# A change to a kernel

A Trainium2 kernel in Tile. Each change is traced through the code before it is run; then its result is given, and at the end why.

## The inputs

The reference program's inputs, by name, type and shape:

~~~text
L0_attn_x: float32 [2, 1024, 512]
L0_attn_Wq: float32 [512, 512]
L0_attn_bq: float32 [512]
L0_attn_Wk: float32 [128, 512]
L0_attn_bk: float32 [128]
L0_attn_Wv: float32 [128, 512]
L0_attn_bv: float32 [128]
L0_attn_Wo: float32 [512, 512]
L0_attn_bo: float32 [512]
L0_ffn_gate_w: float32 [1408, 512]
L0_ffn_up_w: float32 [1408, 512]
L0_ffn_down_w: float32 [512, 1408]
L0_ffn_gate_s: float32 [1408]
L0_ffn_up_s: float32 [1408]
L0_ffn_down_s: float32 [512]
~~~

## The kernel

This version passes the check below.

~~~python
import math
import concourse.bass as bass
import concourse.tile as tile
from concourse import mybir
from concourse.masks import make_identity
F32 = mybir.dt.float32
AF = mybir.ActivationFunctionType
ALU = mybir.AluOpType
AX = mybir.AxisListType
PSUM = bass.MemoryType.PSUM
P = 128
B, T, D = 2, 1024, 512
HQ, HKV, HD = 32, 8, 16
G = HQ // HKV
E = 32
INTER = 1408
NT = T // P
NC = D // P
NF = INTER // P
W = D + 2 * HKV * HD
QK = D + HKV * HD
KV = D + HKV * HD
HALF = 512
NH = T // HALF
TH = HALF // P
SCALE = 1.0 / math.sqrt(HD)
EPS = 1e-5
TB = 512
NB = B * T // TB
TBT = TB // P
def attn_ffn_kernel(tc, x, wqkv, bqkv, wo, bo, rope, wg, wu, wd, gs, us, ds, out):
    nc = tc.nc
    def pool(name, bufs=1, **kw):
        return tc.alloc_tile_pool(name=name, bufs=bufs, **kw)
    base = pool("base")
    ident = base.tile([P, P], F32, name="ident")
    make_identity(nc, ident)
    epst = base.tile([P, 1], F32, name="epst")
    nc.vector.memset(epst, EPS)
    xr = []
    for b in range(B):
        xr_b = base.tile([P, NT, D], F32, name=f"xr{b}")
        xr.append(xr_b)
    dsb = base.tile([P, D], F32, name="dsb")
    gst = base.tile([P, NF], F32, name="gst")
    ust = base.tile([P, NF], F32, name="ust")
    ap1 = pool("ap1")
    ap2 = pool("ap2", 2)
    ap3 = pool("ap3", 3)
    qp1 = pool("qp1", side="right")
    qp2 = pool("qp2", 2, side="right")
    ps_a = pool("ps_a", 2, space=PSUM)
    ps_b = pool("ps_b", 2, space=PSUM)
    ps_v = pool("ps_v", 1, space=PSUM)
    ps_t = pool("ps_t", 1, space=PSUM)
    def load_x(b, t0, t1):
        nc.sync.dma_start(
            out=xr[b][:, t0:t1, :],
            in_=x[b, t0 * P : t1 * P, :].rearrange("(t p) d -> p t d", p=P),
        )
    wqkv_sb = qp1.tile([P, NC, W], F32, name="wqkv_sb")
    bqkv_sb = qp1.tile([P, W], F32, name="bqkv_sb")
    rope_sb = qp1.tile([P, NT, 2, HD], F32, name="rope_sb")
    rows = qp1.tile([P, NT, W], F32, name="rows")
    wo_sb = ap1.tile([P, NC, D], F32, name="wo_sb")
    bo_sb = ap1.tile([P, D], F32, name="bo_sb")
    load_x(0, 0, 1)
    for c in range(NC):
        nc.sync.dma_start(out=wqkv_sb[:, c, :], in_=wqkv[:, c, :])
    nc.sync.dma_start(out=bqkv_sb, in_=bqkv.to_broadcast([P, W]))
    nc.sync.dma_start(out=rope_sb, in_=rope)
    load_x(0, 1, 4)
    load_x(0, 4, 8)
    load_x(1, 0, 4)
    load_x(1, 4, 8)
    nc.sync.dma_start(out=wo_sb, in_=wo)
    nc.sync.dma_start(out=bo_sb, in_=bo.to_broadcast([P, D]))
    nc.sync.dma_start(out=dsb, in_=ds.to_broadcast([P, D]))
    nc.sync.dma_start(out=gst, in_=gs)
    nc.sync.dma_start(out=ust, in_=us)
    ka = ap1.tile([P, NT, G, E], F32, name="ka")
    nc.gpsimd.memset(ka, 1.0)
    qas, vas = [], []
    for i in range(2):
        qa = ap1.tile([P, NT, G, E], F32, name=f"qa{i}")
        nc.gpsimd.memset(qa, 0.0)
        qas.append(qa)
    for i in range(3):
        va = ap1.tile([P, NT, E], F32, name=f"va{i}")
        nc.gpsimd.memset(va, 1.0)
        vas.append(va)
    def transposed(src, dst):
        pt = ps_t.tile([P, 4, P], F32, tag="pt", name="pt")
        for c in range(4):
            nc.tensor.transpose(pt[:, c, :], src(c), ident)
        nc.scalar.copy(dst, pt)
    def qkv(b, t):
        xT = qp2.tile([P, NC, P], F32, tag="xT", name="xT")
        transposed(lambda c: xr[b][:, t, c * P : (c + 1) * P], xT)
        pq = ps_b.tile([P, 2, HALF], F32, tag="pb", name="pq")
        pq = pq.rearrange("p a n -> p (a n)")
        for n0, n1 in ((0, D), (D, W)):
            for c in range(NC):
                nc.tensor.matmul(
                    pq[:, n0:n1], xT[:, c, :], wqkv_sb[:, c, n0:n1], start=c == 0, stop=c == NC - 1
                )
        raw = qp2.tile([P, W], F32, tag="raw", name="raw")
        nc.vector.tensor_tensor(raw, pq[:, 0:W], bqkv_sb, ALU.add)
        nh = HQ + HKV
        heads = raw[:, 0:QK].rearrange("p (h d) -> p h d", d=HD)
        r1 = qp2.tile([P, nh, HD], F32, tag="r1", name="r1")
        r2 = qp2.tile([P, nh, HD], F32, tag="r2", name="r2")
        h2 = HD // 2
        nc.gpsimd.tensor_tensor(
            r1, heads, rope_sb[:, t, 0:1, :].to_broadcast([P, nh, HD]), ALU.mult
        )
        for to, fr in ((0, h2), (h2, 0)):
            nc.gpsimd.tensor_tensor(
                r2[:, :, to : to + h2],
                heads[:, :, fr : fr + h2],
                rope_sb[:, t, 1:2, to : to + h2].to_broadcast([P, nh, h2]),
                ALU.mult,
            )
        nc.vector.tensor_tensor(
            rows[:, t, 0:QK], r1.rearrange("p h d -> p (h d)"), r2.rearrange("p h d -> p (h d)"), ALU.add
        )
        nc.gpsimd.tensor_copy(rows[:, t, KV:W], raw[:, KV:W])
    units = [(b, g) for b in range(B) for g in range(HKV)]
    KT, QT, QBT, MX = {}, {}, {}, {}
    def prep_copies(u):
        g = units[u][1]
        nc.gpsimd.tensor_copy(
            ka[:, :, :, 0:HD],
            rows[:, :, D + g * HD : D + (g + 1) * HD].unsqueeze(2).to_broadcast([P, NT, G, HD]),
        )
        nc.gpsimd.tensor_copy(
            qas[u % 2][:, :, :, 0:HD],
            rows[:, :, g * G * HD : (g + 1) * G * HD].rearrange("p t (j d) -> p t j d", d=HD),
        )
        nc.gpsimd.tensor_copy(vas[u % 3][:, :, 0:HD], rows[:, :, KV + g * HD : KV + (g + 1) * HD])
        KT[u] = ap3.tile([P, T], F32, tag="KT", name=f"KT{u}")
        QT[u] = ap2.tile([P, T], F32, tag="QT", name=f"QT{u}")
    def turned(rows_of, to, half):
        transposed(
            lambda c: rows_of[:, half * TH + c, :, :].rearrange("p j e -> p (j e)"),
            to[:, half * HALF : (half + 1) * HALF].rearrange("p (c n) -> p c n", n=P),
        )
    def prep_turn(u, half):
        turned(ka, KT[u], half)
        turned(qas[u % 2], QT[u], half)
    def max_step(u, t, half, heads):
        if u not in MX:
            MX[u] = ap2.tile([P, NT, G, NH], F32, tag="mx", name=f"mx{u}")
        for j in heads:
            pa = ps_a.tile([P, HALF], F32, tag="pa", name="pa")
            nc.tensor.matmul(
                pa,
                QT[u][j * E : j * E + HD, t * P : (t + 1) * P],
                KT[u][j * E : j * E + HD, half * HALF : (half + 1) * HALF],
                start=True,
                stop=True,
            )
            nc.vector.tensor_reduce(MX[u][:, t, j, half : half + 1], pa, AX.X, ALU.max)
    def max_done(u, half):
        if half == 0:
            QBT[u] = ap2.tile([P, T], F32, tag="QBT", name=f"QBT{u}")
        ts = slice(half * TH, (half + 1) * TH)
        nc.vector.tensor_reduce(
            qas[u % 2][:, ts, :, HD], MX[u][:, ts, :, :], AX.X, ALU.max, negate=True
        )
        turned(qas[u % 2], QBT[u], half)
    def exp_step(u, qh, kc, pair, prob):
        pb = ps_b.tile([P, 2, HALF], F32, tag="pb", name="pb")
        for i in range(2):
            r = slice((2 * pair + i) * E, (2 * pair + i) * E + HD + 1)
            nc.tensor.matmul(
                pb[:, i, :],
                KT[u][r, kc * P : (kc + 1) * P],
                QBT[u][r, qh * HALF : (qh + 1) * HALF],
                start=True,
                stop=True,
            )
        nc.scalar.activation(prob[:, 2 * pair : 2 * pair + 2, :], pb, AF.Exp, scale=SCALE)
    def av_step(u, pv, kc, prob):
        for j in range(G):
            nc.tensor.matmul(
                pv[j * E : (j + 1) * E, :],
                vas[u % 3][:, kc, :],
                prob[:, j, :],
                start=kc == 0,
                stop=kc == NT - 1,
            )
    ATT = {}
    def normalise(u, qh, pv):
        b, g = units[u]
        if b not in ATT:
            ATT[b] = ap1.tile([P, NT, D], F32, tag="att", name=f"att{b}")
        o = ap2.tile([P, HALF], F32, tag="o", name="o")
        nc.vector.tensor_copy(o, pv)
        pt = ps_t.tile([P, TH, P], F32, tag="pt", name="pt")
        for c in range(TH):
            nc.tensor.transpose(pt[:, c, :], o[:, c * P : (c + 1) * P], ident)
        pt = pt.rearrange("p c (j e) -> p c j e", e=E)
        rec = ap2.tile([P, TH, G], F32, tag="rec", name="rec")
        nc.vector.reciprocal(rec, pt[:, :, :, HD])
        nc.vector.tensor_tensor(
            ATT[b][:, qh * TH : (qh + 1) * TH, g * G * HD : (g + 1) * G * HD].rearrange(
                "p c (j d) -> p c j d", d=HD
            ),
            pt[:, :, :, 0:HD],
            rec.unsqueeze(3).to_broadcast([P, TH, G, HD]),
            ALU.mult,
        )
    def stats(mv_t, row, p):
        st = p.tile([P, 6], F32, tag="st", name="st")
        nc.vector.bn_stats(st, row)
        nc.vector.bn_aggr(mv_t, st)
    def rstd(mv, p, n):
        sd = p.tile([P, n], F32, tag="sd", name="sd")
        nc.scalar.activation(sd, mv[:, :, 1], AF.Sqrt, bias=epst)
        rs = p.tile([P, n], F32, tag="rs", name="rs")
        nc.vector.reciprocal(rs, sd)
        return rs
    MV = {}
    def residual_bias(b):
        nc.gpsimd.tensor_tensor(
            xr[b], xr[b], bo_sb.unsqueeze(1).to_broadcast([P, NT, D]), ALU.add
        )
    def project(b, t):
        if b not in MV:
            MV[b] = ap2.tile([P, NT, 2], F32, tag="mv", name=f"mv{b}")
        attT = ap2.tile([P, NC, P], F32, tag="attT", name="attT")
        transposed(lambda c: ATT[b][:, t, c * P : (c + 1) * P], attT)
        py = ps_a.tile([P, D], F32, tag="pa", name="py")
        for c in range(NC):
            nc.tensor.matmul(py, attT[:, c, :], wo_sb[:, c, :], start=c == 0, stop=c == NC - 1)
        nc.vector.tensor_tensor(xr[b][:, t, :], py, xr[b][:, t, :], ALU.add)
        stats(MV[b][:, t, :], xr[b][:, t, :], ap2)
    def norm1(b):
        rs = rstd(MV[b], ap2, NT)
        for t in range(NT):
            nc.vector.tensor_scalar(
                xr[b][:, t, :],
                xr[b][:, t, :],
                MV[b][:, t, 0:1],
                rs[:, t : t + 1],
                ALU.subtract,
                ALU.mult,
            )
    def max_part(u, s):
        return [lambda hs=hs: max_step(u, s // NH, s % NH, hs) for hs in ((0, 1), (2, 3))]
    n_units = len(units)
    n_steps = NH * NT
    for t in range(NT):
        qkv(0, t)
    residual_bias(0)
    for u in (0, 1):
        prep_copies(u)
        for half in range(NH):
            prep_turn(u, half)
        if u == 0:
            for s in range(n_steps):
                for f in max_part(0, s):
                    f()
            max_done(0, 0)
    fp = wg_sb = wu_sb = None
    for u in range(n_units):
        b, g = units[u]
        for s in range(n_steps):
            qh, kc = divmod(s, NT)
            if kc == 0:
                pv = ps_v.tile([P, HALF], F32, tag="pv", name="pv")
                late = None
            beside = max_part(u + 1, s) if u + 1 < n_units else [lambda: None] * 2
            prob = ap2.tile([P, G, HALF], F32, tag="prob", name="prob")
            for pair in range(2):
                exp_step(u, qh, kc, pair, prob)
                beside[pair]()
            if late is not None:
                av_step(u, pv, *late)
            late = (kc, prob)
            if kc == NT - 1:
                av_step(u, pv, *late)
                normalise(u, qh, pv)
            if s == 1:
                max_done(u, 1)
            if s == NT and u + 1 < n_units:
                max_done(u + 1, 0)
            if g == HKV - 2 and b + 1 < B and 1 < s <= NT + 1:
                qkv(b + 1, s - 2)
                if s == NT + 1:
                    residual_bias(b + 1)
            if u + 2 < n_units:
                if s == NT + 2:
                    prep_copies(u + 2)
                if s in (NT + 3, NT + 5):
                    prep_turn(u + 2, (s - NT - 3) // 2)
            if g == 0 and b > 0 and s < NT - 1:
                project(b - 1, s)
                if s == NT - 2:
                    project(b - 1, NT - 1)
                    norm1(b - 1)
        if u == n_units - 3:
            qp2.release()
            qp1.release()
            fp = pool("fp", side="right")
            wg_sb = fp.tile([P, NC, INTER], F32, name="wg_sb")
            wu_sb = fp.tile([P, NC, INTER], F32, name="wu_sb")
            for c in range(NC):
                nc.sync.dma_start(out=wg_sb[:, c, :], in_=wg[:, c, :])
                nc.sync.dma_start(out=wu_sb[:, c, :], in_=wu[:, c, :])
    for t in range(NT):
        project(B - 1, t)
    norm1(B - 1)
    for p in (ps_t, ps_v, ps_b, ps_a, ap3, ap2, ap1):
        p.release()
    fp1 = pool("fp1")
    fp2 = pool("fp2", 2)
    ps_g = pool("ps_g", 2, space=PSUM)
    ps_u = pool("ps_u", 2, space=PSUM)
    ps_d = pool("ps_d", 2, space=PSUM)
    ps_x = pool("ps_x", 2, space=PSUM)
    wd_sb = fp1.tile([P, NF, D], F32, name="wd_sb")
    nc.sync.dma_start(out=wd_sb, in_=wd)
    def tokens(n, t):
        i = n * TBT + t
        return xr[i // NT][:, i % NT, :]
    def ffn_in(n):
        x1T = fp2.tile([P, NC, TB], F32, tag="x1T", name="x1T")
        for t in range(TBT):
            px = ps_x.tile([P, NC, P], F32, tag="px", name="px")
            for c in range(NC):
                nc.tensor.transpose(px[:, c, :], tokens(n, t)[:, c * P : (c + 1) * P], ident)
            nc.vector.tensor_copy(x1T[:, :, t * P : (t + 1) * P], px)
        return x1T
    def ffn_hidden(x1T, h, f):
        pg = ps_g.tile([P, TB], F32, tag="pg", name="pg")
        pu = ps_u.tile([P, TB], F32, tag="pu", name="pu")
        for w, p in ((wg_sb, pg), (wu_sb, pu)):
            for c in range(NC):
                nc.tensor.matmul(
                    p, w[:, c, f * P : (f + 1) * P], x1T[:, c, :], start=c == 0, stop=c == NC - 1
                )
        sg = fp2.tile([P, TB], F32, tag="sg", name="sg")
        nc.scalar.activation(sg, pg, AF.Sigmoid, scale=gst[:, f : f + 1])
        gg = fp2.tile([P, TB], F32, tag="gg", name="gg")
        nc.vector.scalar_tensor_tensor(gg, pg, gst[:, f : f + 1], sg, ALU.mult, ALU.mult)
        nc.vector.scalar_tensor_tensor(h[:, f, :], pu, ust[:, f : f + 1], gg, ALU.mult, ALU.mult)
    def ffn_out(n, h):
        mv = fp2.tile([P, TBT, 2], F32, tag="mv2", name="mv2")
        for t in range(TBT):
            pd = ps_d.tile([P, D], F32, tag="pd", name="pd")
            for f in range(NF):
                nc.tensor.matmul(
                    pd, h[:, f, t * P : (t + 1) * P], wd_sb[:, f, :], start=f == 0, stop=f == NF - 1
                )
            y = fp2.tile([P, D], F32, tag="y", name="y")
            nc.vector.tensor_tensor(y, pd, dsb, ALU.mult)
            nc.vector.tensor_tensor(tokens(n, t), y, tokens(n, t), ALU.add)
            stats(mv[:, t, :], tokens(n, t), fp2)
        rs = rstd(mv, fp2, TBT)
        for t in range(TBT):
            yo = fp2.tile([P, D], F32, tag="yo", name="yo")
            nc.vector.tensor_scalar(
                yo, tokens(n, t), mv[:, t, 0:1], rs[:, t : t + 1], ALU.subtract, ALU.mult
            )
            i = n * TBT + t
            nc.sync.dma_start(out=out[i // NT, (i % NT) * P : (i % NT + 1) * P, :], in_=yo)
    before = None
    x1T = ffn_in(0)
    for n in range(NB):
        h = fp2.tile([P, NF, TB], F32, tag="h", name="h")
        for f in range(NF):
            ffn_hidden(x1T, h, f)
            if f == 1 and before is not None:
                ffn_out(*before)
        before = (n, h)
        if n + 1 < NB:
            x1T = ffn_in(n + 1)
    ffn_out(*before)
    for p in (ps_x, ps_d, ps_u, ps_g, fp2, fp1, fp, base):
        p.release()
def _laid_out(i):
    import numpy as np
    def chunks(w):
        wt = np.asarray(w).T
        return np.ascontiguousarray(wt.reshape(-1, P, wt.shape[1]).transpose(1, 0, 2))
    qkv = [np.asarray(i[f"L0_attn_{k}"]) for k in ("Wq", "Wk", "Wv")]
    bias = [np.asarray(i[f"L0_attn_{k}"]) for k in ("bq", "bk", "bv")]
    inv = (1.0 / np.float32(10000.0) ** (np.arange(0, HD, 2, dtype=np.float32) / np.float32(HD))).astype(
        np.float32
    )
    ang = np.arange(T, dtype=np.float32)[:, None] * inv[None, :]
    cos, sin = np.cos(ang), np.sin(ang)
    rope = np.stack([np.concatenate([cos, cos], 1), np.concatenate([-sin, sin], 1)], 1)
    rope = rope.astype(np.float32).reshape(NT, P, 2, HD).transpose(1, 0, 2, 3)
    return {
        "x": np.asarray(i["L0_attn_x"]),
        "wqkv": chunks(np.concatenate(qkv, 0)),
        "bqkv": np.concatenate(bias)[None, :],
        "wo": chunks(i["L0_attn_Wo"]),
        "bo": np.asarray(i["L0_attn_bo"])[None, :],
        "rope": rope,
        "wg": chunks(i["L0_ffn_gate_w"]),
        "wu": chunks(i["L0_ffn_up_w"]),
        "wd": chunks(i["L0_ffn_down_w"]),
        "gs": np.asarray(i["L0_ffn_gate_s"]).reshape(NF, P).T,
        "us": np.asarray(i["L0_ffn_up_s"]).reshape(NF, P).T,
        "ds": np.asarray(i["L0_ffn_down_s"])[None, :],
    }
def kernel(**inputs):
    import numpy as np
    import concourse.bacc as bacc
    from concourse.bass_utils import run_bass_kernel_spmd
    nc = bacc.Bacc("TRN2", target_bir_lowering=False, num_devices=1)
    arrays, args = {}, []
    for name, a in _laid_out(inputs).items():
        a = np.ascontiguousarray(a)
        arrays[f"in_{name}_dram"] = a
        args.append(
            nc.dram_tensor(f"in_{name}_dram", a.shape, mybir.dt.from_np(a.dtype), kind="ExternalInput").ap()
        )
    args.append(nc.dram_tensor("out_0_dram", (B, T, D), F32, kind="ExternalOutput").ap())
    with tile.TileContext(nc) as tc:
        attn_ffn_kernel(tc, *args)
    r = run_bass_kernel_spmd(nc, [arrays], core_ids=[0])
    return r.results[0]["out_0_dram"]
~~~

## The check

Each version is built for the chip and then run in the instruction-level simulator with its race detector on. The run must end, and the outputs must be finite and agree with the reference within bounds. A version can fail by a data race, a semaphore race, a deadlock, NaN or inf, wrong values, a read of memory that it has not written, or a refusal by the build. The simulator fills memory that was never written with NaN and refuses most reads of bytes that still belong to an earlier tile. Tile gives a tile its slot at its first write; tiles of one tag take their slots in the order in which the code first writes them, while other ready work may be reordered; a deadlock over slots is found when the kernel is built.

## Change 1, to the kernel above

~~~diff
--- before.py
+++ after.py
@@ -49,8 +49,8 @@
     ap3 = pool("ap3", 3)
     qp1 = pool("qp1", side="right")
     qp2 = pool("qp2", 2, side="right")
-    ps_a = pool("ps_a", 2, space=PSUM)
-    ps_b = pool("ps_b", 2, space=PSUM)
+    ps_a = pool("ps_a", 3, space=PSUM)
+    ps_b = pool("ps_b", 3, space=PSUM)
     ps_v = pool("ps_v", 1, space=PSUM)
     ps_t = pool("ps_t", 1, space=PSUM)
     def load_x(b, t0, t1):
@@ -61,7 +61,7 @@
     wqkv_sb = qp1.tile([P, NC, W], F32, name="wqkv_sb")
     bqkv_sb = qp1.tile([P, W], F32, name="bqkv_sb")
     rope_sb = qp1.tile([P, NT, 2, HD], F32, name="rope_sb")
-    rows = qp1.tile([P, NT, W], F32, name="rows")
+    rows = [qp1.tile([P, NT, W], F32, name=f"rows{b}") for b in range(B)]
     wo_sb = ap1.tile([P, NC, D], F32, name="wo_sb")
     bo_sb = ap1.tile([P, D], F32, name="bo_sb")
     load_x(0, 0, 1)
@@ -94,22 +94,28 @@
         for c in range(4):
             nc.tensor.transpose(pt[:, c, :], src(c), ident)
         nc.scalar.copy(dst, pt)
+    XT, AT = {}, {}
+    def qkv_turn(b, t):
+        XT[b, t] = qp2.tile([P, NC, P], F32, tag="xT", name="xT")
+        transposed(lambda c: xr[b][:, t, c * P : (c + 1) * P], XT[b, t])
     def qkv(b, t):
-        xT = qp2.tile([P, NC, P], F32, tag="xT", name="xT")
-        transposed(lambda c: xr[b][:, t, c * P : (c + 1) * P], xT)
-        pq = ps_b.tile([P, 2, HALF], F32, tag="pb", name="pq")
-        pq = pq.rearrange("p a n -> p (a n)")
+        xT = XT.pop((b, t))
+        raw = qp2.tile([P, W], F32, tag="raw", name="raw")
         for n0, n1 in ((0, D), (D, W)):
+            pq = ps_a.tile([P, HALF], F32, tag="pa", name="pq")
             for c in range(NC):
                 nc.tensor.matmul(
-                    pq[:, n0:n1], xT[:, c, :], wqkv_sb[:, c, n0:n1], start=c == 0, stop=c == NC - 1
+                    pq[:, 0 : n1 - n0],
+                    xT[:, c, :],
+                    wqkv_sb[:, c, n0:n1],
+                    start=c == 0,
+                    stop=c == NC - 1,
                 )
-        raw = qp2.tile([P, W], F32, tag="raw", name="raw")
-        nc.vector.tensor_tensor(raw, pq[:, 0:W], bqkv_sb, ALU.add)
+            nc.vector.tensor_tensor(raw[:, n0:n1], pq[:, 0 : n1 - n0], bqkv_sb[:, n0:n1], ALU.add)
         nh = HQ + HKV
         heads = raw[:, 0:QK].rearrange("p (h d) -> p h d", d=HD)
-        r1 = qp2.tile([P, nh, HD], F32, tag="r1", name="r1")
-        r2 = qp2.tile([P, nh, HD], F32, tag="r2", name="r2")
+        r1 = qp1.tile([P, nh, HD], F32, tag="r1", name="r1")
+        r2 = qp1.tile([P, nh, HD], F32, tag="r2", name="r2")
         h2 = HD // 2
         nc.gpsimd.tensor_tensor(
             r1, heads, rope_sb[:, t, 0:1, :].to_broadcast([P, nh, HD]), ALU.mult
@@ -121,23 +127,28 @@
                 rope_sb[:, t, 1:2, to : to + h2].to_broadcast([P, nh, h2]),
                 ALU.mult,
             )
-        nc.vector.tensor_tensor(
-            rows[:, t, 0:QK], r1.rearrange("p h d -> p (h d)"), r2.rearrange("p h d -> p (h d)"), ALU.add
-        )
-        nc.gpsimd.tensor_copy(rows[:, t, KV:W], raw[:, KV:W])
+        nc.gpsimd.tensor_tensor(
+            rows[b][:, t, 0:QK],
+            r1.rearrange("p h d -> p (h d)"),
+            r2.rearrange("p h d -> p (h d)"),
+            ALU.add,
+        )
+        nc.gpsimd.tensor_copy(rows[b][:, t, KV:W], raw[:, KV:W])
     units = [(b, g) for b in range(B) for g in range(HKV)]
     KT, QT, QBT, MX = {}, {}, {}, {}
     def prep_copies(u):
-        g = units[u][1]
+        b, g = units[u]
         nc.gpsimd.tensor_copy(
             ka[:, :, :, 0:HD],
-            rows[:, :, D + g * HD : D + (g + 1) * HD].unsqueeze(2).to_broadcast([P, NT, G, HD]),
+            rows[b][:, :, D + g * HD : D + (g + 1) * HD].unsqueeze(2).to_broadcast([P, NT, G, HD]),
         )
         nc.gpsimd.tensor_copy(
             qas[u % 2][:, :, :, 0:HD],
-            rows[:, :, g * G * HD : (g + 1) * G * HD].rearrange("p t (j d) -> p t j d", d=HD),
-        )
-        nc.gpsimd.tensor_copy(vas[u % 3][:, :, 0:HD], rows[:, :, KV + g * HD : KV + (g + 1) * HD])
+            rows[b][:, :, g * G * HD : (g + 1) * G * HD].rearrange("p t (j d) -> p t j d", d=HD),
+        )
+        nc.gpsimd.tensor_copy(
+            vas[u % 3][:, :, 0:HD], rows[b][:, :, KV + g * HD : KV + (g + 1) * HD]
+        )
         KT[u] = ap3.tile([P, T], F32, tag="KT", name=f"KT{u}")
         QT[u] = ap2.tile([P, T], F32, tag="QT", name=f"QT{u}")
     def turned(rows_of, to, half):
@@ -145,12 +156,11 @@
             lambda c: rows_of[:, half * TH + c, :, :].rearrange("p j e -> p (j e)"),
             to[:, half * HALF : (half + 1) * HALF].rearrange("p (c n) -> p c n", n=P),
         )
-    def prep_turn(u, half):
-        turned(ka, KT[u], half)
-        turned(qas[u % 2], QT[u], half)
-    def max_step(u, t, half, heads):
+    def max_pair(u, s, heads):
+        t, half = divmod(s, NH)
         if u not in MX:
             MX[u] = ap2.tile([P, NT, G, NH], F32, tag="mx", name=f"mx{u}")
+        made = []
         for j in heads:
             pa = ps_a.tile([P, HALF], F32, tag="pa", name="pa")
             nc.tensor.matmul(
@@ -160,43 +170,55 @@
                 start=True,
                 stop=True,
             )
+            made.append((j, pa))
+        for j, pa in made:
             nc.vector.tensor_reduce(MX[u][:, t, j, half : half + 1], pa, AX.X, ALU.max)
-    def max_done(u, half):
+    def max_rows(u, half):
         if half == 0:
             QBT[u] = ap2.tile([P, T], F32, tag="QBT", name=f"QBT{u}")
         ts = slice(half * TH, (half + 1) * TH)
         nc.vector.tensor_reduce(
             qas[u % 2][:, ts, :, HD], MX[u][:, ts, :, :], AX.X, ALU.max, negate=True
         )
-        turned(qas[u % 2], QBT[u], half)
-    def exp_step(u, qh, kc, pair, prob):
-        pb = ps_b.tile([P, 2, HALF], F32, tag="pb", name="pb")
-        for i in range(2):
-            r = slice((2 * pair + i) * E, (2 * pair + i) * E + HD + 1)
+    def exp_pair(u, s, heads, prob):
+        qh, kc = divmod(s, NT)
+        made = []
+        for j in heads:
+            pb = ps_b.tile([P, HALF], F32, tag="pb", name="pb")
+            r = slice(j * E, j * E + HD + 1)
             nc.tensor.matmul(
-                pb[:, i, :],
+                pb,
                 KT[u][r, kc * P : (kc + 1) * P],
                 QBT[u][r, qh * HALF : (qh + 1) * HALF],
                 start=True,
                 stop=True,
             )
-        nc.scalar.activation(prob[:, 2 * pair : 2 * pair + 2, :], pb, AF.Exp, scale=SCALE)
-    def av_step(u, pv, kc, prob):
+            made.append((j, pb))
+        for j, pb in made:
+            nc.scalar.activation(prob[:, j, :], pb, AF.Exp, scale=SCALE)
+    PV = {}
+    def av(u, s, prob):
+        qh, kc = divmod(s, NT)
+        if kc == 0:
+            PV[u, qh] = ps_v.tile([P, HALF], F32, tag="pv", name="pv")
         for j in range(G):
             nc.tensor.matmul(
-                pv[j * E : (j + 1) * E, :],
+                PV[u, qh][j * E : (j + 1) * E, :],
                 vas[u % 3][:, kc, :],
                 prob[:, j, :],
                 start=kc == 0,
                 stop=kc == NT - 1,
             )
+        if kc == NT - 1:
+            o = ap2.tile([P, HALF], F32, tag="o", name="o")
+            nc.vector.tensor_copy(o, PV.pop((u, qh)))
+            PV["o"] = (u, qh, o)
     ATT = {}
-    def normalise(u, qh, pv):
+    def normalise():
+        u, qh, o = PV.pop("o")
         b, g = units[u]
         if b not in ATT:
             ATT[b] = ap1.tile([P, NT, D], F32, tag="att", name=f"att{b}")
-        o = ap2.tile([P, HALF], F32, tag="o", name="o")
-        nc.vector.tensor_copy(o, pv)
         pt = ps_t.tile([P, TH, P], F32, tag="pt", name="pt")
         for c in range(TH):
             nc.tensor.transpose(pt[:, c, :], o[:, c * P : (c + 1) * P], ident)
@@ -226,11 +248,13 @@
         nc.gpsimd.tensor_tensor(
             xr[b], xr[b], bo_sb.unsqueeze(1).to_broadcast([P, NT, D]), ALU.add
         )
+    def project_turn(b, t):
+        AT[b, t] = ap2.tile([P, NC, P], F32, tag="attT", name="attT")
+        transposed(lambda c: ATT[b][:, t, c * P : (c + 1) * P], AT[b, t])
     def project(b, t):
         if b not in MV:
             MV[b] = ap2.tile([P, NT, 2], F32, tag="mv", name=f"mv{b}")
-        attT = ap2.tile([P, NC, P], F32, tag="attT", name="attT")
-        transposed(lambda c: ATT[b][:, t, c * P : (c + 1) * P], attT)
+        attT = AT.pop((b, t))
         py = ps_a.tile([P, D], F32, tag="pa", name="py")
         for c in range(NC):
             nc.tensor.matmul(py, attT[:, c, :], wo_sb[:, c, :], start=c == 0, stop=c == NC - 1)
@@ -247,59 +271,74 @@
                 ALU.subtract,
                 ALU.mult,
             )
-    def max_part(u, s):
-        return [lambda hs=hs: max_step(u, s // NH, s % NH, hs) for hs in ((0, 1), (2, 3))]
     n_units = len(units)
     n_steps = NH * NT
+    beside = {}
+    def at(u, s, *calls):
+        n = u * n_steps + s
+        beside.setdefault(n, []).extend(calls)
+    for u in range(n_units):
+        if u:
+            at(u, 0, lambda u=u: max_rows(u, 1))
+            at(u, 1, normalise)
+            at(u, 2, lambda u=u: turned(qas[u % 2], QBT[u], 1))
+        at(u, 10, normalise)
+        if u + 1 < n_units:
+            at(u, NT, lambda u=u: max_rows(u + 1, 0))
+            at(u, NT + 3, lambda u=u: turned(qas[(u + 1) % 2], QBT[u + 1], 0))
+        if u + 2 < n_units:
+            at(u, NT + 2, lambda u=u: prep_copies(u + 2))
+            for half in range(NH):
+                at(u, NT + 4 + 2 * half, lambda u=u, half=half: turned(ka, KT[u + 2], half))
+                at(
+                    u,
+                    NT + 5 + 2 * half,
+                    lambda u=u, half=half: turned(qas[u % 2], QT[u + 2], half),
+                )
+    for b in range(1, B):
+        for t in range(NT):
+            u, s = (b - 1) * HKV + 2 + t // 2, (3, 6)[t % 2]
+            at(u, s, lambda b=b, t=t: qkv_turn(b, t))
+            at(u, s + 1, lambda b=b, t=t: qkv(b, t))
+        at((b - 1) * HKV + 6, 3, lambda b=b: residual_bias(b))
+        for t in range(NT):
+            at(b * HKV, t + 1, lambda b=b, t=t: project_turn(b - 1, t))
+            at(b * HKV, t + 2, lambda b=b, t=t: project(b - 1, t))
+        at(b * HKV, NT + 3, lambda b=b: norm1(b - 1))
+    order = tc.manual_schedule()
+    order.__enter__()
+    qkv_turn(0, 0)
     for t in range(NT):
+        if t + 1 < NT:
+            qkv_turn(0, t + 1)
         qkv(0, t)
     residual_bias(0)
     for u in (0, 1):
         prep_copies(u)
         for half in range(NH):
-            prep_turn(u, half)
+            turned(ka, KT[u], half)
+            turned(qas[u], QT[u], half)
         if u == 0:
             for s in range(n_steps):
-                for f in max_part(0, s):
-                    f()
-            max_done(0, 0)
+                for heads in ((0, 1), (2, 3)):
+                    max_pair(0, s, heads)
+            for half in range(NH):
+                max_rows(0, half)
+                turned(qas[0], QBT[0], half)
     fp = wg_sb = wu_sb = None
+    late = None
     for u in range(n_units):
-        b, g = units[u]
         for s in range(n_steps):
-            qh, kc = divmod(s, NT)
-            if kc == 0:
-                pv = ps_v.tile([P, HALF], F32, tag="pv", name="pv")
-                late = None
-            beside = max_part(u + 1, s) if u + 1 < n_units else [lambda: None] * 2
             prob = ap2.tile([P, G, HALF], F32, tag="prob", name="prob")
-            for pair in range(2):
-                exp_step(u, qh, kc, pair, prob)
-                beside[pair]()
+            for i in range(2):
+                exp_pair(u, s, (2 * i, 2 * i + 1), prob)
+                if u + 1 < n_units:
+                    max_pair(u + 1, s, (2 - 2 * i, 3 - 2 * i))
             if late is not None:
-                av_step(u, pv, *late)
-            late = (kc, prob)
-            if kc == NT - 1:
-                av_step(u, pv, *late)
-                normalise(u, qh, pv)
-            if s == 1:
-                max_done(u, 1)
-            if s == NT and u + 1 < n_units:
-                max_done(u + 1, 0)
-            if g == HKV - 2 and b + 1 < B and 1 < s <= NT + 1:
-                qkv(b + 1, s - 2)
-                if s == NT + 1:
-                    residual_bias(b + 1)
-            if u + 2 < n_units:
-                if s == NT + 2:
-                    prep_copies(u + 2)
-                if s in (NT + 3, NT + 5):
-                    prep_turn(u + 2, (s - NT - 3) // 2)
-            if g == 0 and b > 0 and s < NT - 1:
-                project(b - 1, s)
-                if s == NT - 2:
-                    project(b - 1, NT - 1)
-                    norm1(b - 1)
+                av(*late)
+            late = (u, s, prob)
+            for f in beside.get(u * n_steps + s, ()):
+                f()
         if u == n_units - 3:
             qp2.release()
             qp1.release()
@@ -309,9 +348,15 @@
             for c in range(NC):
                 nc.sync.dma_start(out=wg_sb[:, c, :], in_=wg[:, c, :])
                 nc.sync.dma_start(out=wu_sb[:, c, :], in_=wu[:, c, :])
+    av(*late)
+    normalise()
+    project_turn(B - 1, 0)
     for t in range(NT):
+        if t + 1 < NT:
+            project_turn(B - 1, t + 1)
         project(B - 1, t)
     norm1(B - 1)
+    order.__exit__(None, None, None)
     for p in (ps_t, ps_v, ps_b, ps_a, ap3, ap2, ap1):
         p.release()
     fp1 = pool("fp1")
~~~

### Trace

1. The hunks, in order.
- PSUM pools: `ps_a` goes 2→3 and `ps_b` 2→3; `ps_v` and `ps_t` stay at 1.
- `rows` becomes a list of two tiles.
- `qkv` splits into `qkv_turn` and `qkv`. `pq` moves to tag "pa", bias is added per half, `r1`/`r2` move to `qp1`, and the rope add moves to GpSimd.
- `prep_copies` reads `rows[b]`; `prep_turn` goes away.
- `max_step`→`max_pair`, `max_done`→`max_rows`, `exp_step`→`exp_pair` with one-bank `pb`.
- `av` owns `PV` and the copy to `o`; `normalise` pops it.
- `project` splits in two. A table `beside` fixes the step of each call, `late` crosses units, and `tc.manual_schedule()` wraps the attention part.

2. PSUM space. "pa" is [128,512] fp32 = 2048 B, one bank, ×3. "pb" is now also one bank, ×3. "pv" 1 and "pt" (4·128·4 = 2048 B) 1. The sum is 8 banks of 8. The later FFN pools open after the release and take 8.

3. SBUF space. `rows` doubles to 2·24576 B, so a sum is needed, with 32 B padding.
- base: 512+32+2·16384+2048+64+64 = 35488.
- ap1: wo 8192, bo 2048, ka 4096, qa 8192, va 3072, att 16384 = 41984.
- ap2: QT 4096, QBT 4096, mx 256, o 2048, rec 64, prob 8192, attT 2048, mv 64, st 32, sd 32, rs 32 = 20960, ×2 = 41920.
- ap3: 3·4096 = 12288. Left total 131680.
- qp1: 12288+3072+1024+49152+2560+2560 = 70656. qp2: 2·(2048+3072) = 10240. Right total 80896.
- All: 212576 B. The Trainium skill's SBUF page gives 224−16 ≈ 208 KiB = 212992 B. The margin is a few hundred bytes. It fits, though any hidden constants larger than that would break it; those are not printed. With `r1`, `r2` still doubled the sum would be 217696, so their move to `qp1` is what makes room.
- FFN phase: 35488 + fp 45056 + fp1 22528 + fp2 about 78080 = about 181152, with room.

4. Does the new `qkv` stay legal? `pq[:, 0 : n1 - n0]` has 512 then 256 columns, each inside one bank with its own `start`. `raw[:, n0:n1]` is covered 0..768. The GpSimd add reads `r1`, `r2` and writes `rows[b]`, all SBUF, so the rule that GpSimd cannot touch PSUM is kept. `raw` gets its data from VectorE.

5. "xT" has 2 slots. Startup order is turn 0, turn 1, qkv 0, turn 2, qkv 1: turn 2 takes the slot of tile 0, whose reads stand earlier. In the table a turn sits at step 3 or 6 and its `qkv` at 4 or 7, so only one is live.

6. Is `rows[1]` complete before its first read? `u = 2 + t // 2` gives t=0 at unit 2, t=7 at (5,6) and (5,7). The first `prep_copies` with b=1 is for unit 8, at (6,10). `rows[0]` is read last for unit 7 at (5,10), and is never overwritten. `residual_bias(1)` at (6,3) follows `qkv_turn(1,7)` at (5,6), so the projection still sees plain x.

7. Maximum path. `t, half = divmod(s, NH)` gives t=0..3 for s=0..7. `max_rows(u + 1, 0)` runs at (u,8) and needs t 0..3: written. `max_rows(u, 1)` runs at (u,0) and needs t 4..7, finished at (u−1,15). Heads (2,3) then (0,1) cover all four. Unit 0 gets both halves in the prologue, and the `if u:` guard skips them later.

8. Is `qas` overwritten too soon? `prep_copies(u+2)` at (u,10) writes `qas[u % 2]`. Its last reader for unit u is `turned(qas[u % 2], QBT[u], 1)` at (u,2). Half 0 for unit u+1 is turned at (u,11) from the other buffer, with its column HD written at (u,8). QBT half 0 is first read at (u+1,0), half 1 is written at (u+1,2) and first read at (u+1,8). The order holds.

9. `ka`: copied at (u,10), turned at 12 and 14. `QT[u+2]` is turned at 13 and 15. `max_pair(u+2)` starts at (u+1,0). All writes precede it; step 15's calls are issued inside step 15.

10. Slots of the unit tiles. KT has 3: `KT[u+2]` is first written at (u,12) while u and u+1 live, and u−1 ended at (u−1,15). QT has 2: at (u,13) only u+1 is still read, since `QT[u]` was last used in unit u−1. QBT has 2: `QBT[u+1]` at (u,11) beside `QBT[u]`. mx has 2: `MX[u+1]` from (u,0), while `MX[u]` is read at (u,0). No first write needs a release that stands later, so in-order issue makes no cycle here.

11. `vas`: (u,10) writes `vas[(u+2)%3]`, the buffer of unit u−1. The lagging `av(u−1,15)` now runs at (u,0), before it. This was the new risk of carrying `late` across units, and ten steps separate them.

12. prob, 2 slots: step s writes one while `av(*late)` reads s−1; s−2 was read in step s−1. Across units `late` holds prob of (u−1,15), still one back. `av` with kc=7 issues at (u,8) and (u+1,0), copies `pv` to `o`, and only the following `av` takes "pv" again. The single slot suffices.

13. `PV["o"]`: set at (u,8), popped at (u,10); set at (u+1,0), popped at (u+1,1). The end sets it by `av(*late)` and pops it by `normalise()`. No KeyError and no overwrite. `o` then goes through `pt`, whose matmul-side writes and VectorE reads are in one tile.

14. Projection of batch 0. At (8,1) the list holds `normalise` first, since that loop filled the table first, then `project_turn(0,0)`. So `ATT[0]` is complete for unit 7. At (8,t+2) `project(t)` precedes `project_turn(t+1)`. The last turn is at (8,8), the last project at (8,9), norm at (8,11). `ATT[1]` takes the single "att" slot at (8,10), after the last read at (8,8). A swap of 8 and 10 would have been a deadlock; the numbers exclude it.

15. PSUM pairs. Each `max_pair` takes two "pa" and each `exp_pair` two "pb", then drains both; the third slot waits only on reads already written. Two heads are different row tiles; the tensor engine tiling rule forbids them from accessing the same bank at the same time, and separate tiles give separate banks. The four `pv` matmuls are column tiles with all 128 rows in different quadrants, so each `start` clears only its own quadrant.

16. Pool release after unit 13: the last `prep_copies(15)` is at (13,10), so `qp1` has no later reader. The body of `tc.manual_schedule()` is not printed; taken as program order, steps 5 to 15 leave no wait on a later instruction.

17. Closures bind `u`, `half`, `b`, `t` by default arguments, and `made` holds each head with its tile.

18. Weighing. No race, unwritten read or wrong operand was found. The riskiest access is the reuse of the single "att" slot at (8,10), closed by `at(b * HKV, t + 1, ...)`, whose last trip is step 8. The residual risk is the small SBUF margin and the unprinted scheduler call. The forecast is a pass.

Verdict before the run: it passes the check (chance of passing: 79 in 100).

### Result

The version passed the check. It also gave the right result on a Trainium2 chip.

## Why change 1 passed

A near version deadlocked:

~~~text
DeadlockException: Deadlock detected!
Tile att1_5441 (needed by I-5449, InstTensorTensor from kernel.py::228) is waiting for a slot of tag 'att' of pool 'ap1' (bufs=1); all of that tag's slots are held by att0_910.
Tile pa_5471 (needed by I-5472, InstMatmult from kernel.py::166) is waiting for a slot of tag 'pa' (without tag= or offset=, a tile's tag is its name) of pool 'ps_a' (bufs=3); all of that tag's slots are held by pa_5457, pa_5459, pa_5469.
If the tiles on a line above must be live at the same time, raise bufs= for their tag or give some of them another tag.
  line 470, in kernel: with tile.TileContext(nc) as tc:
~~~

From that version to this one:

~~~diff
--- before.py
+++ after.py
@@ -283,8 +283,8 @@
             at(u, 1, normalise)
             at(u, 2, lambda u=u: turned(qas[u % 2], QBT[u], 1))
-        at(u, 9, normalise)
+        at(u, 10, normalise)
         if u + 1 < n_units:
             at(u, NT, lambda u=u: max_rows(u + 1, 0))
-            at(u, NT + 2, lambda u=u: turned(qas[(u + 1) % 2], QBT[u + 1], 0))
+            at(u, NT + 3, lambda u=u: turned(qas[(u + 1) % 2], QBT[u + 1], 0))
         if u + 2 < n_units:
             at(u, NT + 2, lambda u=u: prep_copies(u + 2))
@@ -303,8 +303,7 @@
         at((b - 1) * HKV + 6, 3, lambda b=b: residual_bias(b))
         for t in range(NT):
-            u, s = b * HKV + t // 4, (3, 4, 5, 6)[t % 4]
-            at(u, s, lambda b=b, t=t: project_turn(b - 1, t))
-            at(u, s + 1, lambda b=b, t=t: project(b - 1, t))
-        at(b * HKV + 1, 8, lambda b=b: norm1(b - 1))
+            at(b * HKV, t + 1, lambda b=b, t=t: project_turn(b - 1, t))
+            at(b * HKV, t + 2, lambda b=b, t=t: project(b - 1, t))
+        at(b * HKV, NT + 3, lambda b=b: norm1(b - 1))
     order = tc.manual_schedule()
     order.__enter__()
~~~

The place most easily broken is the single slot of tag `att` in `ap1`. `ATT[1]` is first written by unit 8's first `normalise`, at (8,10), while `project_turn(0, t)` still has to read `ATT[0]` during that unit. Its reads stand at `at(b * HKV, t + 1, ...)`, so the last trip, t = 7, is at (8,8), two steps before that write. The slot is free in the code's own order.

The near version placed the turns at `u, s = b * HKV + t // 4, (3, 4, 5, 6)[t % 4]`. Tiles t = 4..7 of batch 0 were then turned in unit 9, after unit 8's first `normalise` needed a slot for `ATT[1]`. The message says this: `att1_5441` waits and `att0_910` holds the only slot. The second line, a matmul waiting for `pa` with all three slots held, is likely a consequence: the reductions that would free those slots stand behind the blocked VectorE multiply of `normalise`.

The deciding rule comes from the message and from the check's account of slots: a tile's first write waits for a free slot, and the last reader of the tile that holds it must not stand behind work that waits for that write. That the printed order is kept under `tc.manual_schedule()` is likely; its body is not printed.

The trace in hindsight. The forecast was right. Step 14 decided it: last turn of batch 0 at (8,8), `ATT[1]` at (8,10), and the remark that the opposite order would deadlock, which the near version's message bears out. Recounted: 8 PSUM banks, 212576 B of SBUF against about 208 KiB, and the unit and step numbers of steps 6 to 13. The result settles the SBUF margin doubt of step 3: unprinted constants did not exceed the space. Step 16 rested on the unprinted body of `tc.manual_schedule()`, taken as program order; the pass and the near deadlock agree with that but do not prove it.

To carry over. When calls are spread over a step table in a fixed order, list for each single-slot tag the step of the old tile's last read and of the new tile's first write, and check that the read comes first at the batch boundary.
